# A change to a kernel

A Trainium2 kernel in raw Bass. Each change is traced through the code before it is run; then its result is given, and at the end why.

## The inputs

From the reference program:

~~~python
kernel_name = 'mk_seq_postln_d1_jaxref_r8_22b9d2'
_drawn_inputs = setup_inputs
def setup_inputs(seed: int=0):
    np.random.seed(seed)
    _w = jnp.asarray
    def _L0_attn_setup():
        import jax, jax.numpy as jnp
        import numpy as np
        B, S, E, H = (8, 128, 128, 16)
        EPS = 0.001
        key = jax.random.key(seed)
        ks = jax.random.split(key, 5)
        x = jax.random.normal(ks[0], (B, S, E), dtype=jnp.float32)
        Wq = jax.random.normal(ks[1], (E, E), dtype=jnp.float32) * 0.02
        Wk = jax.random.normal(ks[2], (E, E), dtype=jnp.float32) * 0.02
        Wv = jax.random.normal(ks[3], (E, E), dtype=jnp.float32) * 0.02
        rel_table = jax.random.normal(ks[4], (2 * S - 1, H), dtype=jnp.float32) * 0.02
        gamma = jnp.ones((E,), dtype=jnp.float32)
        beta = jnp.zeros((E,), dtype=jnp.float32)
        return {'x': x, 'Wq': Wq, 'Wk': Wk, 'Wv': Wv, 'rel_table': rel_table, 'gamma': gamma, 'beta': beta}
    _L0_attn_in = _L0_attn_setup()
    def _L0_ffn_setup():
        import jax, jax.numpy as jnp
        import numpy as np
        TOP_K = 4
        key = jax.random.key(seed)
        ks = jax.random.split(key, 5)
        B, T, D = (2, 128, 128)
        P, PD = (32, 32)
        return {'x': jax.random.normal(ks[0], (B, T, D), dtype=jnp.float32), 'hasher_w': jax.random.normal(ks[1], (PD, D), dtype=jnp.float32) * 0.03, 'keys': jax.random.normal(ks[2], (P, PD), dtype=jnp.float32) * 0.1, 'values_down': jax.random.normal(ks[3], (P, D, PD), dtype=jnp.float32) * 0.01, 'values_up': jax.random.normal(ks[4], (P, PD, D), dtype=jnp.float32) * 0.01, 'scale': jnp.full((1,), 0.1, dtype=jnp.float32)}
    _L0_ffn_in = _L0_ffn_setup()
    _d = {'L0_attn_x': _L0_attn_in['x'], 'L0_attn_Wq': _L0_attn_in['Wq'], 'L0_attn_Wk': _L0_attn_in['Wk'], 'L0_attn_Wv': _L0_attn_in['Wv'], 'L0_attn_rel_table': _L0_attn_in['rel_table'], 'L0_attn_gamma': _L0_attn_in['gamma'], 'L0_attn_beta': _L0_attn_in['beta'], 'L0_ffn_hasher_w': _L0_ffn_in['hasher_w'], 'L0_ffn_keys': _L0_ffn_in['keys'], 'L0_ffn_values_down': _L0_ffn_in['values_down'], 'L0_ffn_values_up': _L0_ffn_in['values_up'], 'L0_ffn_scale': _L0_ffn_in['scale']}
    _x0 = _d['L0_attn_x']
    _d['L0_attn_x'] = jax.random.normal(jax.random.fold_in(jax.random.key(seed), 1), (4, 512, 128), dtype=_x0.dtype)
    del _x0
    return _d
def setup_inputs(seed=0):
    import zlib
    import numpy as np
    out = dict(_drawn_inputs(seed))
    spreads = {'L0_attn_gamma': (1.0, 0.2), 'L0_attn_beta': (0.0, 0.1)}
    factors = {'L0_attn_Wq': 8.0,
     'L0_attn_Wk': 8.0,
     'L0_ffn_hasher_w': 42.005,
     'L0_ffn_keys': 41.407,
     'L0_ffn_values_down': 44.173,
     'L0_ffn_values_up': 40.714}
    for name, (base, spread) in spreads.items():
        noise = np.random.default_rng([zlib.crc32(name.encode()), seed]).standard_normal(out[name].shape)
        drawn = base * np.exp(spread * noise) if base else spread * noise
        out[name] = jnp.asarray(drawn.astype(out[name].dtype))
    for name, factor in factors.items():
        out[name] = (out[name] * factor).astype(out[name].dtype)
    return out
~~~

## The kernel

This version passes the check below. Parts that the changes do not touch are left out, as marked.

~~~python
import concourse.bass as bass
from concourse import mybir
from contextlib import ExitStack
def bass_postln_attention_product_key_ffn(nc, x, w_q, w_k, w_v, rel_table, gamma, beta,
                                          hasher_w, keys, values_down, values_up, ffn_scale, out):
    F32, BF16 = mybir.dt.float32, mybir.dt.bfloat16
    ALU, ACT, AX = mybir.AluOpType, mybir.ActivationFunctionType, mybir.AxisListType
    B, S, E = x.shape
    H = rel_table.shape[1]
    D = E // H
    P = 128
    C = S // P
    J = 4
    G = H // J
    U = G * C
    NE, PD = keys.shape
    NJ = P // PD
    FJ = NE // NJ
    PAIRS, HALF_TILE = G // 2, 16
    TOPK = 4
    PARTS = 3
# ... lines 22 to 24 left out
    LEAD = 7
    EARLY = (LEAD - 1) * C
    HPB = S // H
    LAST = rel_table.shape[0] - 1
    NWIN = S
    TILE = 32
    EPS_ATTENTION, EPS_LN = 1e-3, 1e-5
    FILLER, MARK = -3.0e38, 3.0e38
    def constant_from(h):
        return min(max(-(-(LAST - S + HPB + HPB * h) // HPB), 0), H)
    CG = sum(constant_from((g + 1) * J - 1) == 0 for g in range(G))
# ... lines 36 to 39 left out
    with ctx:
# ... lines 41 to 44 left out
        def sem(name):
            return ctx.enter_context(nc.semaphore(name))
        ident, ident_bf = sb("ident", [P, P]), sb("ident_bf", [P, P], BF16)
        minus_half = sb("minus_half", [P, C])
        wq_sb, wk_sb, wv_sb = sb("wq_sb", [P, E]), sb("wk_sb", [P, E]), sb("wv_sb", [P, E])
        gamma_sb, beta_sb = sb("gamma_sb", [P, E]), sb("beta_sb", [P, E])
        hasher_sb, keys_sb, keys_t = sb("hasher_sb", [PD, E]), sb("keys_sb", [NE, PD]), sb("keys_t", [PD, NE])
        sim_w = sb("sim_w", [P, NE])
# ... lines 53 to 55 left out
        rel_win = sb("rel_win", [P, NWIN // P, P])
        rel_t = sb("rel_t", [P, NWIN])
        x_sb = sb("x_sb", [P, B, C, E])
        parts = sb("parts", [P, B, 2, PARTS, S], BF16)
        resid = sb("resid", [P, 2, 2, S])
        v_all = sb("v_all", [P, C, H, B, D])
# ... lines 62 to 64 left out
        shift_parts = sb("shift_parts", [P, P // (J * C), J * C], BF16)
# ... lines 66 to 71 left out
        bias_t = sb("bias_t", [P, 2, S])
        bias_v = sb("bias_v", [P, C, H, B, D])
# ... lines 74 to 78 left out
        x1, x1_t = sb("x1", [P, 2, C, E]), sb("x1_t", [P, S])
        sim, top, taken = sb("sim", [P, C, NE + 8 - TOPK]), sb("top", [P, C, 8]), sb("taken", [P, C, 8])
        sdiff, sexp = sb("sdiff", [P, C, NE]), sb("sexp", [P, C, NE])
        marked, wexp = sb("marked", [P, C, NE + 8 - TOPK]), sb("wexp", [P, C, NE])
        wsum, winv = sb("wsum", [P, C]), sb("winv", [P, C])
        w_tok, w_res = sb("w_tok", [P, C, NE]), sb("w_res", [P, C, NE])
        w_parts, w_t = sb("w_parts", [P, C, PARTS, NE], BF16), sb("w_t", [PARTS * NE, S], BF16)
        spread = sb("spread", [PARTS * NE, FJ, NJ, PD], BF16)
        w_rows = sb("w_rows", [P, FJ, S])
        tanh_sb = sb("tanh_sb", [P, 3, S])
        hid = sb("hid", [P, FJ, S])
        y, y_out = sb("y", [P, C, E]), sb("y_out", [P, C, E])
        st_ps = pb("st_ps", [P, 3, S])
        sm_ps = pb("sm_ps", [P, 2, S])
        ov_ps = pb("ov_ps", [P, S])
        mi_ps = pb("mi_ps", [P, S])
        si_ps = pb("si_ps", [P, S])
        parts_dram = nc.dram_tensor("parts_dram", [B, 2, PARTS * D, H, S], BF16, kind="Internal").ap()
        rel_dram = nc.dram_tensor("rel_dram", [NWIN + P // H, H], F32, kind="Internal").ap()
# ... lines 98 to 104 stand in the diff
        high_made, resid_made, v_copied = sem("high_made"), sem("resid_made"), sem("v_copied")
        first_mid, first_split, mid_made, low_made = sem("first_mid"), sem("first_split"), sem("mid_made"), sem("low_made")
        last_copied, last_resid = sem("last_copied"), sem("last_resid")
        first_written = sem("first_written")
        parts_written = [sem(f"parts_written{b}") for b in range(B)]
        stack_loaded = [sem(f"stack_loaded{g}") for g in range(G)]
        shift_loaded = [sem(f"shift_loaded{g}") for g in range(G)]
        table_mm, table_copied = sem("table_mm"), sem("table_copied")
        bias_mm, bias_copied, bias_turned, bias_kept = (
            sem("bias_mm"), sem("bias_copied"), sem("bias_turned"), sem("bias_kept"))
        scores_ready, probs_ready, pv_done = sem("scores_ready"), sem("probs_ready"), sem("pv_done")
        sm_ready, max_ready = sem("sm_ready"), sem("max_ready")
        shift_chain, shift_split = sem("shift_chain"), sem("shift_split")
        v_ready, o_copied, rsum_ready = sem("v_ready"), sem("o_copied"), sem("rsum_ready")
        xb_ready = sem("xb_ready")
        misc_ready, misc_done, hidden_made = sem("misc_ready"), sem("misc_done"), sem("hidden_made")
        side_ready, side_done = sem("side_ready"), sem("side_done")
        dve_step, pool_step, act_step = sem("dve_step"), sem("pool_step"), sem("act_step")
        spread_made, w_split, w_chain = sem("spread_made"), sem("w_split"), sem("w_chain")
        tail_spread, tail_copied = sem("tail_spread"), sem("tail_copied")
        tail_made, late_step, late_pool = sem("tail_made"), sem("late_step"), sem("late_pool")
        tail_down, tail_normed = sem("tail_down"), sem("tail_normed")
        tail_up, tail_y, half_made = sem("tail_up"), sem("tail_y"), sem("half_made")
        weighed, tail_weighed = sem("weighed"), sem("tail_weighed")
        y_made, y_stored = sem("y_made"), sem("y_stored")
# ... lines 130 to 160 left out
        def here(n, attention, experts, more, late):
            if n in SPREAD and not attention:
                return False
            return (late if n[:2] == "up" else attention if n in OWN else experts) and (more or n != "shift0")
        def jobs_at(kind, u):
            table = {SECOND: SECOND_JOBS, LAST_ONE: LAST_JOBS, TAIL: TAIL_JOBS}.get(kind, JOBS)
            return table.get(u, ([], []))
# ... lines 168 to 203 left out
        POOL_STEPS = ["bias", "aeps", "acentre", "apow", "ascale", "gamma", "resid", "beps", "bcentre", "bpow",
# ... lines 205 to 217 left out
        ACT_TAIL = ["tanh0", "sexp"] + [f"tanh{j}" for j in TAIL_DOWN[1:]]
        def act_at(f, name):
            return f * len(ACT_STEPS) + ((ACT_TAIL if f == B - 1 else ACT_STEPS).index(name) + 1)
        def turned_bank(b):
            return [st_ps[:, 0, :], ov_ps[:, :], sm_ps[:, 0, :], sm_ps[:, 1, :]][b]
        def qk_bank(b, a):
            return [(st_ps[:, 1, :], st_ps[:, 2, :]), (mi_ps[:, :], si_ps[:, :])][b % 2][a]
        def v_bank(b):
            return [st_ps[:, 0, :], ov_ps[:, :]][b % 2]
# ... lines 227 to 233 stand in the diff
            return t == 0
        def apart(engine):
            engine.sem_inc(waits_met, 1)
        def rounds(engine, round_):
            for t, kind in enumerate(KINDS[:-1]):
                round_(t, *kind)
        def half_of(rows, half):
            return rows[half * (S // 2):(half + 1) * (S // 2)].rearrange("(c p) e -> p c e", p=P)
        block = ctx.enter_context(nc.Block())
        @block.sync
        def _(sp):
            def load_slice(t, g):
                if not is0(t):
                    sp.wait_ge(scores_ready, (t - 1) * (J * U) + J * C * (g + 1))
                    apart(sp)
                for a, stack in enumerate((q_stack, k_stack)):
                    rows = [[H * S, PARTS * D], [0, PARTS]] if a == 0 else [[0, PARTS], [H * S, PARTS * D]]
                    src = bass.AP(parts_dram.tensor, (t * 2 + a) * PARTS * D * H * S + g * J * S, rows + [[1, J * S]])
                    sp.dma_start(stack[0:TERMS, g * J:(g + 1) * J, :], src).then_inc(stack_loaded[g], 16)
            def load_shift(t, g):
                sp.wait_ge(misc_done, shift_job(t, g, is_kept))
                sp.dma_start(q_stack[SHIFT_ROW:SHIFT_ROW + PARTS, g * J:(g + 1) * J, :]
                             .rearrange("i h (c q) -> i (h c) q", c=C), shift_rows[:, :]).then_inc(shift_loaded[g], 16)
# ... lines 257 to 269 stand in the diff
                         bass.AP(rel_table.tensor, LAST * H, [[0, NWIN + P // H - LAST - 1], [1, H]])).then_inc(rel_written, 16)
            def load_tables():
                sp.wait_ge(rel_written, 32)
                sp.dma_start(rel_win[:], bass.AP(rel_dram.tensor, 0, [[H, P], [H * P, NWIN // P], [1, P]])) \
                  .then_inc(rel_loaded, 16)
                sp.dma_start(hasher_sb[:], hasher_w).then_inc(keys_loaded, 16)
# ... lines 276 to 283 stand in the diff
                        else:
                            sp.wait_ge(*((high_made, a + 1), (first_mid, a + 1), (first_split, a + 1))[i])
                        rows = parts_dram[b, a, :, heads].rearrange("(i d) h s -> i h d s" if a == 0 else
# ... lines 287 to 292 stand in the diff
            load_slice(0, 0)
            write_parts(0, slice(J, H), parts_written[0])
            sp.wait_ge(parts_written[0], 2 * PARTS * 16)
            for g in range(1, G):
                load_slice(0, g)
            load_shift(0, 0)
            sp.dma_start(gamma_sb[:], bass.AP(gamma.tensor, 0, [[0, P], [1, E]])).then_inc(rows_loaded, 16)
            sp.dma_start(scale_sb[:], bass.AP(ffn_scale.tensor, 0, [[0, P], [1, 1]])).then_inc(rows_loaded, 16)
            write_parts(1, slice(0, H), parts_written[1])
            sp.dma_start(down_sb[:], values_down.rearrange("n d p -> d n p")).then_inc(experts_loaded, 16)
            sp.dma_start(up_sb[:], values_up.rearrange("(j n) p d -> (n p) j d", j=FJ)).then_inc(experts_loaded, 16)
            def round_(t, attention, experts, more, late):
                if attention:
                    if not is0(t):
                        load_slice(t, G - 1)
                    load_shift(t, 1)
                    for b in [1] if t == 0 else range(2, B) if t == 1 else []:
                        sp.wait_ge(parts_written[b], 2 * PARTS * 16)
# ... lines 311 to 313 left out
                    if is0(t):
                        write_parts(2, slice(0, H), parts_written[2])
# ... lines 316 to 327 left out
            def store(f):
                sp.wait_ge(y_made, f + 1)
                apart(sp)
                sp.dma_start(out[f].rearrange("(c p) e -> p c e", p=P), y_out[:]).then_inc(y_stored, 16)
            rounds(sp, round_)
            store(B - 2)
            sp.wait_ge(y_made, B)
            apart(sp)
            sp.dma_start(half_of(out[B - 1], 0), y_out[:, 0:C // 2]).then_inc(y_stored, 16)
            sp.wait_ge(y_stored, 16 * (B + 1) + 1)
        @block.gpsimd
        def _(pool):
            def split_shift(t, g):
                n, m = t * G + g, neg_max[:, g % 2, :]
                pool.wait_ge(max_ready, n * (J * C) + J * C)
                if not (is0(t) and g == 0):
                    pool.wait_ge(misc_ready, shift_job(t, g - 1, is_misc) if g else shift_job(t - 1, G - 1, is_misc))
                    apart(pool)
                nc.gpsimd.tensor_copy(shift_parts[:, 0, :], m).then_inc(shift_chain, 1)
                pool.wait_ge(shift_chain, n * 3 + 1)
                nc.gpsimd.tensor_sub(shift_res[:], m, shift_parts[:, 0, :]).then_inc(shift_chain, 1)
                pool.wait_ge(shift_chain, n * 3 + 2)
                apart(pool)
                nc.gpsimd.tensor_copy(shift_parts[:, 1, :], shift_res[:]).then_inc(shift_chain, 1)
                pool.wait_ge(shift_chain, n * 3 + 3)
                nc.gpsimd.tensor_sub(shift_parts[:, 2, :], shift_res[:], shift_parts[:, 1, :]).then_inc(shift_split, 1)
            def fetch_values(t, g):
# ... lines 355 to 358 left out
                nc.gpsimd.tensor_copy(v_cur[:, :, g * J:(g + 1) * J, first:first + D],
                                      v_all[:, :, g * J:(g + 1) * J, t, :]).then_inc(v_ready, 1)
# ... lines 361 to 393 left out
            def low_parts(b):
                for a in range(2):
                    pool.wait_ge(mid_made, split_count(b, a))
                    nc.gpsimd.tensor_sub(parts[:, b, a, 2, :], resid[:, b % 2, a], parts[:, b, a, 1, :]) \
                        .then_inc(low_made, 1)
            nc.gpsimd.memset(ident[:], 0.0).then_inc(consts_made, 1)
            pool.wait_ge(consts_made, 1)
            nc.gpsimd.affine_select(out=ident[:], in_=ident[:], compare_op=ALU.not_equal, fill=1.0, base=0,
                                    pattern=[[-1, P]], channel_multiplier=1).then_inc(consts_made, 1)
            two_ones = 1.0019378662109375
            pool.wait_ge(consts_made, 2)
            nc.gpsimd.memset(k_stack[64:P].bitcast(F32), two_ones).then_inc(stack_set, 1)
            pool.wait_ge(stack_set, 1)
            nc.gpsimd.memset(v_cur[:], 0.0).then_inc(consts_made, 1)
            nc.gpsimd.memset(minus_half[:], -0.5).then_inc(consts_made, 1)
            nc.gpsimd.memset(sim[:, :, NE:], FILLER)
            nc.gpsimd.memset(taken[:, :, TOPK:], FILLER).then_inc(consts_made, 1)
            nc.gpsimd.memset(shift_parts[:], 0.0).then_inc(consts_made, 1)
            pool.wait_ge(consts_made, 6)
            nc.gpsimd.tensor_copy(ident_bf[:], ident[:]).then_inc(consts_made, 1)
# ... lines 414 to 418 left out
            i.then_inc(consts_made, 1)
# ... lines 420 to 423 left out
            pool.wait_ge(beta_loaded, 16)
# ... lines 425 to 428 left out
            pool.wait_ge(v_copied, B)
            for g in range(G):
                fetch_values(0, g)
            for a in range(2):
                pool.wait_ge(last_copied, a + 1)
                nc.gpsimd.tensor_sub(resid[:, 1, a], resid[:, 1, a], parts[:, B - 1, a, 0, :]).then_inc(last_resid, 1)
# ... lines 435 to 438 left out
            for i in range(PARTS):
                rows = slice(i * NE, (i + 1) * NE)
                pool.wait_ge(consts_made, 8)
                if i:
                    pool.wait_ge(spread_made, i)
                nc.gpsimd.tensor_copy(spread[rows], ident[rows, rows].rearrange("r (j n) -> r j n", j=FJ).unsqueeze(3)
                                      .to_broadcast([NE, FJ, NJ, PD])).then_inc(spread_made, 1)
# ... lines 446 to 499 left out
            nc.gpsimd.tensor_tensor(sdiff[:], sim[:, :, 0:NE], top[:, :, 0:1].to_broadcast([P, C, NE]),
# ... lines 501 to 512 left out
        def _(act):
            def copy(dst, src, scale=1.0):
                return nc.scalar.activation(dst, src, ACT.Copy, scale=scale)
            def middle_parts(b):
                for a in range(2):
                    act.wait_ge(*((last_resid, a + 1) if b == B - 1 else (resid_made, 2 * b + a + 1)))
                    copy(parts[:, b, a, 1, :], resid[:, b % 2, a]).then_inc(mid_made if b else first_mid, 1)
            def x_copy(b):
                act.wait_ge(x_turned, b + 1)
                copy(x_t(b), turned_bank(b)).then_inc(xt_copied, 1)
            def high_parts(b):
# ... lines 524 to 529 stand in the diff
            middle_parts(0)
            x_copy(2)
            x_copy(3)
# ... lines 533 to 550 stand in the diff
                    act.wait_ge(bias_turned, g - CG - 1)
                n = constant_from((g + 1) * J - 1) + 1
                turned = bias_t[:, g % 2, :].rearrange("p (a r) -> p r a", r=H)
                made = bias_banks(g)[0][:, 0:n * HPB].rearrange("p (r a) -> p r a", r=n)
                copy(turned[:, 0:n, :], made)
                copy(turned[:, n:, :], made[:, n - 1:n, :].to_broadcast([P, H - n, HPB])).then_inc(bias_copied, 1)
            def bias_keep(g):
                act.wait_ge(bias_turned, g - CG + 1)
                copy(bias_v[:, :, g * J:(g + 1) * J].rearrange("p c j b d -> p c (j b d)"),
                     bias_banks(g)[1].rearrange("p (c n) -> p c n", c=C)).then_inc(bias_kept, 1)
            def bias_spread():
                act.wait_ge(bias_mm, 1)
                n = CG * J * B * D
                copy(bias_v[:, :, 0:CG * J].rearrange("p c h b d -> p c (h b d)"),
                     st_ps[:, 2, 0:n].unsqueeze(1).to_broadcast([P, C, n])).then_inc(bias_kept, 1)
            def shift_copy(t, g):
                act.wait_ge(misc_ready, shift_job(t, g, is_misc))
                if not (is0(t) and g == 0):
                    act.wait_ge(shift_loaded[(g - 1) % G], 16 * (t if g == 0 else t + 1))
# ... lines 570 to 582 stand in the diff
                n = t * U + u
                act.wait_ge(scores_ready, J * n + j + 1)
                if j == 0 and not (is0(t) and u < 2):
                    act.wait_ge(pv_done, n - 1)
                nc.scalar.activation(probs[:, u % 2, j, :], st_ps[:, score_bank(u * J + j), :], ACT.Exp,
                                     scale=SCORE_SCALE).then_inc(probs_ready, 1)
            def o_copy(t, n, in_round):
                act.wait_ge(pv_done, t * U + 2 * C * (n + 1))
                if not (is0(t) and n == 0):
                    name = f"o{(n - 1) % PAIRS}"
                    act.wait_ge(*((side_ready, job(in_round, name, is_side)) if is_side(name) else
                                  (misc_ready, job(in_round, name, is_misc))))
                copy(o_sb[:], ov_ps[:]).then_inc(o_copied, 1)
            def expert_copy(t, name):
                f = t - 1
                if name == "x1t":
                    act.wait_ge(misc_ready, job(t, name, is_misc))
                    copy(x1_t[:], mi_ps[:]).then_inc(misc_done, 1)
                    return
                if name == "sim":
                    act.wait_ge(misc_ready, job(t, name, is_misc))
                    copy(sim[:, :, 0:NE], mi_ps[:, 0:C * NE].rearrange("p (c n) -> p c n", c=C)).then_inc(misc_done, 1)
                    return
                if name == "wt":
                    act.wait_ge(side_ready, job(t, name, is_side))
                    copy(w_t[:], si_bf[0:PARTS * NE, 0:S]).then_inc(side_done, 1)
                elif name in SPREAD:
# ... lines 610 to 613 left out
                    copy(w_rows[:, j], si_ps[:]).then_inc(side_done, 1)
                else:
                    act.wait_ge(misc_ready, job(t, name, is_misc))
                    j = int(name[4:])
                    nc.scalar.activation(tanh_sb[:, j % 3, :], mi_ps[:], ACT.Tanh, scale=0.5).then_inc(act_step, 1)
            def round_(t, attention, experts, more, late):
                def copies(half):
                    for name in half:
                        if name.startswith("shift") and here(name, attention, experts, more, late):
                            shift_copy(*((t, int(name[5:])) if name != "shift0" else (t + 1, 0)))
                        elif name in ("x1t", "sim", "wt") + SPREAD or name.startswith("down"):
                            if here(name, attention, experts, more, late):
                                expert_copy(t, name)
                for u in range(U):
                    before, behind = jobs_at((attention, experts, more, late), u)
# ... lines 629 to 634 stand in the diff
                        o_copy(t, 0, t)
                    copies(before)
                    if u == 8 and experts:
                        act.wait_ge(pool_step, pool_at(t - 1, "sdiff"))
                        nc.scalar.activation(sexp[:], sdiff[:], ACT.Exp).then_inc(act_step, 1)
                    if attention:
                        exp(t, u, J - 1)
                    copies(behind)
            rounds(act, round_)
# ... lines 644 to 648 left out
            copy(o_sb[:], ov_ps[:]).then_inc(o_copied, 1)
# ... lines 650 to 662 left out
            for n, j in enumerate(TAIL_POOL):
                act.wait_ge(tail_spread, j + 1)
                copy(w_rows[:, j], tail_bank(j)).then_inc(tail_copied, 1)
# ... lines 666 to 669 left out
        def _(dve):
            nc.vector.memset(q_stack[64:P].bitcast(F32), 0.0).then_inc(rows_cleared, 1)
            def resids(b):
                for a in range(2):
                    dve.wait_ge(high_made, 2 * b + a + 1)
                    nc.vector.tensor_sub(resid[:, b % 2, a], qk_bank(b, a), parts[:, b, a, 0, :]).then_inc(resid_made, 1)
            def v_copy(b):
                dve.wait_ge(v_made, b + 1)
                nc.vector.tensor_copy(v_all[:, :, :, b, :].rearrange("p c h d -> p (c h) d"),
                                      v_bank(b).rearrange("p (n d) -> p n d", d=D)).then_inc(v_copied, 1)
            resids(0)
            for a in range(2):
                dve.wait_ge(first_mid, a + 1)
                nc.vector.tensor_sub(parts[:, 0, a, 2, :], resid[:, 0, a], parts[:, 0, a, 1, :]).then_inc(first_split, 1)
# ... lines 684 to 689 left out
            def maximum(t, pos, c):
                n, g = t * U + pos, (pos // J) % G
                dve.wait_ge(sm_ready, C * n + c + 1)
                if pos % J == 0 and c == 0 and not (is0(t) and pos // J < 2):
                    dve.wait_ge(shift_split, t * G + pos // J - 1)
# ... lines 695 to 699 left out
            def attend(t, n, in_round):
# ... lines 701 to 703 left out
                else:
                    dve.wait_ge(misc_ready, job(in_round, name, is_misc))
# ... lines 706 to 715 left out
            def add_bias(f, part):
                heads = slice(part.start // D, part.stop // D)
                dve.wait_ge(side_done if part.start == 0 else misc_done,
                            job(f, "o0", is_side) if part.start == 0 else job(f + 1, f"o{PAIRS - 1}", is_kept))
                nc.vector.tensor_tensor(z[:, :, part].rearrange("p c (h d) -> p c h d", d=D),
                                        attn[:, :, part].rearrange("p c (h d) -> p c h d", d=D),
                                        bias_v[:, :, heads, f, :], ALU.add).then_inc(tail_made, 1)
# ... lines 723 to 773 left out
            def expert_steps(t, u, s, place):
# ... lines 775 to 785 left out
                elif at == place["stats_b"]:
                    dve.wait_ge(pool_step, pool_at(f, "resid"))
# ... lines 788 to 806 left out
            def late_y(f, in_round):
                dve.wait_ge(side_ready, job(in_round, f"up{FJ - 1}", is_side))
                nc.vector.scalar_tensor_tensor(out=flat(y), in0=x1[:, f % 2].rearrange("p c e -> p (c e)"), scalar=2.0, in1=si_ps[:],
                                               op0=ALU.mult, op1=ALU.add).then_inc(side_done, 1)
            def late_stats_of(f, in_round, chunks=range(C)):
                dve.wait_ge(side_done, job(in_round, f"up{FJ - 1}", is_side))
# ... lines 813 to 918 left out
        def _(pe):
            mi_bf, si_bf = mi_ps[:, :].bitcast(BF16), si_ps[:, :].bitcast(BF16)
            pitch = rel_t[:, :].ap[0][0]
# ... lines 922 to 926 left out
            def make_qk(b, a):
                pe.wait_ge(xt_copied, b + 1)
                if b >= 2:
                    pe.wait_ge(high_made, 2 * (b - 2) + a + 1)
                    pe.wait_ge(resid_made, 2 * (b - 2) + a + 1)
                nc.tensor.matmul(qk_bank(b, a), (wq_sb, wk_sb)[a][:], x_t(b), start=True, stop=True).then_inc(qk_made, 1)
            def make_v(b):
                pe.wait_ge(xt_copied, b + 1)
                if b >= 2:
                    pe.wait_ge(v_copied, b - 1)
# ... lines 937 to 940 left out
            def tiled(dst, weights, moving, **flags):
                for n in range(weights.shape[-1] // TILE):
                    i = nc.tensor.matmul(dst[n * TILE:(n + 1) * TILE], weights[:, n * TILE:(n + 1) * TILE], moving,
                                         **flags)
                return i
            def tiled_turn(dst, src, idn):
                for n in range(src.shape[-1] // TILE):
                    i = nc.tensor.transpose(dst[n * TILE:(n + 1) * TILE], src[:, n * TILE:(n + 1) * TILE], idn)
                return i
            def whole(dst, weights, moving, **flags):
                return nc.tensor.matmul(dst, weights, moving, **flags)
            def maximum_scores(t, pos, c, product=tiled):
                n, h = t * U + pos, pos % U
                k = C * n + c
                if pos % J == 0 and c == 0:
                    pe.wait_ge(stack_loaded[pos // J % G], 32 * (t + pos // U) + 32)
                if not (is0(t) and pos == 0 and c < 2):
                    pe.wait_ge(max_ready, k - 1)
                product(sm_ps[:, c % 2, :], q_stack[0:SHIFT_ROW, h, c * P:(c + 1) * P], k_stack[0:SHIFT_ROW, h, :],
                        start=True, stop=True).then_inc(sm_ready, 1)
            def scores(t, u, j):
                n, g, kc, k = t * U + u, u // C, u % C, u * J + j
                if j == 0 and kc == 0:
                    pe.wait_ge(shift_loaded[g], 16 * t + 16)
                if not (is0(t) and k < 3):
                    pe.wait_ge(probs_ready, J * n + j + 1 - scores_since(k))
                tiled(st_ps[:, score_bank(k), :], k_stack[:, g * J + j, kc * P:(kc + 1) * P],
                      q_stack[:, g * J + j, :], start=True, stop=True).then_inc(scores_ready, 1)
# ... lines 969 to 974 stand in the diff
                last = n == B * U - 1
                if not last:
                    pe.wait_ge(probs_ready, J * n + J)
                for j in range(J):
                    if last:
                        pe.wait_ge(probs_ready, J * n + j + 1)
                    i = nc.tensor.matmul(ov_ps[j * TILE:(j + 1) * TILE, :], v_cur[:, kc, g * J + j, :],
                                         probs[:, u % 2, j, :], start=(g % 2 == 0 and kc == 0),
                                         stop=(g % 2 == 1 and kc == C - 1))
                i.then_inc(pv_done, 1)
            def turn(dst, src, idn):
                return nc.tensor.transpose(dst, src, idn)
            def up(f, j, in_round):
                if j == 0:
                    count = job(in_round, f"up{FJ - 1}", is_side) - 1
# ... lines 990 to 992 left out
                for c in range(C):
                    i = tiled(si_ps[:, c * P:(c + 1) * P], hid[:, j, c * P:(c + 1) * P], up_sb[:, j, :],
# ... lines 995 to 1009 left out
            def misc(t, name, kind):
# ... lines 1011 to 1031 left out
                elif name.startswith("shift"):
                    g = int(name[5:])
                    pe.wait_ge(shift_split, (t + 1 if g == 0 else t) * G + g + 1)
                    i = tiled_turn(mi_bf[:, 0:P], shift_parts[:].rearrange("p i n -> p (i n)"), ident_bf[:])
                elif name == "x1t":
                    if t < B:
                        pe.wait_ge(pool_step, pool_at(f, "bscale"))
                    for c in range(C):
                        if t == B:
                            pe.wait_ge(tail_normed, c + 1)
                        i = turn(bank[:, c * P:(c + 1) * P], x1[:, f % 2, c, :], ident[:])
                elif name == "sim":
                    pe.wait_ge(misc_done, job(t, "x1t", is_kept))
                    for c in range(C):
                        i = tiled(bank[:, c * NE:(c + 1) * NE], x1_t[:, c * P:(c + 1) * P], sim_w[:],
                                  start=True, stop=True)
                elif name == "wt":
                    pe.wait_ge(w_split, f + 1)
                    pe.wait_ge(spread_made, PARTS)
                    for c in range(C):
                        i = tiled_turn(si_bf[0:PARTS * NE, c * P:(c + 1) * P],
                                       w_parts[:, c].rearrange("p i n -> p (i n)"), ident_bf[:])
                elif name in SPREAD:
                    pe.wait_ge(side_done, job(t, "wt", is_side))
                    i = spread_weights(bank[:, :], int(name[1:]))
                else:
                    j = int(name[4:])
                    if j == 0:
                        pe.wait_ge(experts_loaded, 32)
                    i = tiled(mi_ps[:], down_sb[:, j * NJ:(j + 1) * NJ, :].rearrange("k n d -> k (n d)"), x1_t[:],
                              start=True, stop=True)
                i.then_inc(ready, 1)
            def spread_weights(bank, j, product=tiled):
                return product(bank, spread[:, j].rearrange("r n p -> r (n p)"), w_t[:], start=True, stop=True)
            early = [divmod(k, C) for k in range(EARLY)]
            def early_maxima(n, most=J * C + 2):
# ... lines 1068 to 1081 stand in the diff
            make_v(1)
# ... lines 1083 to 1148 stand in the diff
                    for name in half:
                        if here(name, *kind):
                            misc(t, name, kind)
                for u in range(U):
                    before, behind = jobs_at(kind, u)
                    todo = maxima_of(t, u, more) if attention else []
                    def maxima(k):
                        for pos_c in todo[k:k + 1] if k < C - 1 else todo[k:]:
                            maximum_scores(t, *pos_c)
                    def score(*heads):
                        for j in heads:
                            if attention:
                                scores(t, u, j)
# ... lines 1162 to 1168 stand in the diff
                    elif u == 0 and experts:
                        values(t - 1, U - 1)
                    maxima(2)
                    jobs(before)
                    score(3)
                    maxima(3)
                    jobs(behind)
            rounds(pe, round_)
            def keep_running(bank, n):
                for _ in range(n):
                    nc.tensor.matmul(bank, ident_bf[:], k_stack[:, 0, :], start=True, stop=True)
            def tail_spreading(j):
                spread_weights(tail_bank(j), j, product=whole).then_inc(tail_spread, 1)
# ... lines 1182 to 1188 left out
            for c in range(C):
                i = turn(mi_ps[:, c * P:(c + 1) * P], o_sb[:, c * P:(c + 1) * P], ident[:])
            i.then_inc(misc_ready, 1)
            for j in range(FJ):
                up(f - 1, j, B)
            keep_running(st_ps[:, 0, :], 8)
# ... lines 1195 to 1246 left out
        args.append(nc.dram_tensor(name, a.shape, _mybir.dt.from_np(a.dtype), kind="ExternalInput").ap())
# ... lines 1248 to 1251 left out
~~~

## The check

Each version is built for the chip and then run in the instruction-level simulator with its race detector on. The run must end, and the outputs must be finite and agree with the reference within bounds. A version can fail by a data race, a semaphore race, a deadlock, NaN or inf, wrong values, a read of memory that it has not written, or a refusal by the build. The simulator fills memory that was never written with NaN and refuses most reads of bytes that still belong to an earlier tile. The race detector takes semaphore waits and drains, with what follows from them, as order. Queue order serves between TensorE's matmuls and transposes, except in the row-tile case below; on another engine it does not order a compute instruction's write after an earlier compute instruction's read, whatever the distance. It also counts as data races, when nothing orders them, two engines on one PSUM bank and 32-partition quadrant, reads included; two matmuls from different row tiles of one tiling mode into one bank and quadrant; and two Pool instructions in which different Q7 cores both read or both write the same 16 partitions, the cores being counted from each operand's start partition. A wait on an engine's compute instruction covers its earlier compute instructions. Most reads of SBUF or PSUM bytes last written under another tensor's name are refused, padding included.

## Change 1, to the kernel above

~~~diff
--- before.py
+++ after.py
@@ -98,7 +98,8 @@
         waits_met = sem("waits_met")
         consts_made, stack_set, rows_cleared = sem("consts_made"), sem("stack_set"), sem("rows_cleared")
         x_loaded = [sem(f"x_loaded{b}") for b in range(B)]
-        proj_loaded, rows_loaded, beta_loaded = sem("proj_loaded"), sem("rows_loaded"), sem("beta_loaded")
+        rows_loaded, beta_loaded = sem("rows_loaded"), sem("beta_loaded")
+        proj_loaded = [sem(f"proj_loaded{n}") for n in "qkv"]
         rel_written, rel_loaded = sem("rel_written"), sem("rel_loaded")
         keys_loaded, experts_loaded = sem("keys_loaded"), sem("experts_loaded")
         x_turned, xt_copied, qk_made, v_made = sem("x_turned"), sem("xt_copied"), sem("qk_made"), sem("v_made")
@@ -227,7 +228,7 @@
         def x_t(b):
             return hid[:, b, :]
         def bias_banks(g):
-            return [(st_ps[:, 0, :], st_ps[:, 2, :]), (st_ps[:, 1, :], st_ps[:, 0, :])][(g - CG) % 2]
+            return st_ps[:, g - CG, :], ov_ps[:, :]
         def split_count(b, a):
             return 2 * (b - 1) + a + 1
         def is0(t):
@@ -257,13 +258,8 @@
             sp.sem_inc(y_stored, 1)
             def load_x(b):
                 sp.dma_start(x_sb[:, b], x[b].rearrange("(c p) e -> p c e", p=P)).then_inc(x_loaded[b], 16)
-            load_x(0)
-            sp.dma_start(wq_sb[:], w_q).then_inc(proj_loaded, 16)
-            load_x(1)
-            sp.dma_start(wk_sb[:], w_k).then_inc(proj_loaded, 16)
-            load_x(2)
-            load_x(3)
-            sp.dma_start(wv_sb[:], w_v).then_inc(proj_loaded, 16)
+            for b in range(B):
+                load_x(b)
             sp.dma_start(beta_sb[:], bass.AP(beta.tensor, 0, [[0, P], [1, E]])).then_inc(beta_loaded, 16)
             sp.dma_start(rel_dram[0:LAST + 1, :], rel_table).then_inc(rel_written, 16)
             sp.dma_start(rel_dram[LAST + 1:, :],
@@ -276,8 +272,6 @@
                 sp.dma_start(keys_sb[:], keys).then_inc(keys_loaded, 16)
             def write_parts(b, heads, written):
                 for i in range(PARTS):
-                    if b == 0 and heads.start == 0 and i == 1:
-                        load_tables()
                     for a in range(2):
                         if b:
                             sp.wait_ge(low_made, split_count(b, a))
@@ -287,6 +281,7 @@
                                                                    "(d i) h s -> i h d s", i=PARTS)
                         sp.dma_start(rows[i], parts[heads.start * D:heads.stop * D, b, a, i]).then_inc(written, 16)
             write_parts(0, slice(0, J), first_written)
+            load_tables()
             sp.wait_ge(first_written, 2 * PARTS * 16)
             sp.wait_ge(stack_set, 1)
             sp.wait_ge(rows_cleared, 1)
@@ -524,6 +519,8 @@
                 for a in range(2):
                     act.wait_ge(qk_made, 2 * b + a + 1)
                     copy(parts[:, b, a, 0, :], qk_bank(b, a)).then_inc(high_made, 1)
+            for dst, src, loaded in ((wq_sb, w_q, proj_loaded[0]), (wk_sb, w_k, proj_loaded[1]), (wv_sb, w_v, proj_loaded[2])):
+                nc.scalar.dma_start(dst[:], src).then_inc(loaded, 16)
             x_copy(0)
             x_copy(1)
             high_parts(0)
@@ -533,18 +530,13 @@
             high_parts(1)
             middle_parts(1)
             high_parts(2)
+            act.wait_ge(table_mm, 1)
+            copy(rel_t[:], mi_ps[:, :]).then_inc(table_copied, 1)
+            act.wait_ge(table_mm, 2)
+            copy(keys_t[:], si_ps[0:PD, 0:NE]).then_inc(table_copied, 1)
             middle_parts(2)
-            act.wait_ge(table_mm, 1)
-            copy(rel_t[:], st_ps[:, 0, :]).then_inc(table_copied, 1)
-            act.wait_ge(table_mm, 2)
-            copy(keys_t[:], st_ps[0:PD, 1, 0:NE]).then_inc(table_copied, 1)
             act.wait_ge(table_mm, 3)
-            copy(sim_w[:], st_ps[:, 2, 0:NE]).then_inc(table_copied, 1)
-            high_parts(B - 1)
-            for a in range(2):
-                act.wait_ge(low_made, split_count(1, a))
-                copy(resid[:, 1, a], qk_bank(B - 1, a)).then_inc(last_copied, 1)
-            middle_parts(B - 1)
+            copy(sim_w[:], si_ps[:, 0:NE]).then_inc(table_copied, 1)
             def bias_copy(g):
                 act.wait_ge(bias_mm, g - CG + 2)
                 if g >= CG + 2:
@@ -570,13 +562,16 @@
                 copy(shift_rows[:, :], mi_bf[0:PARTS * J * C, 0:P]).then_inc(misc_done, 1)
             mi_bf, si_bf = mi_ps[:, :].bitcast(BF16), si_ps[:, :].bitcast(BF16)
             bias_spread()
-            for g in range(CG, G):
+            high_parts(B - 1)
+            for a in range(2):
+                act.wait_ge(low_made, split_count(1, a))
+                copy(resid[:, 1, a], qk_bank(B - 1, a)).then_inc(last_copied, 1)
+            bias_copy(CG)
+            shift_copy(0, 0)
+            for g in range(CG + 1, G):
                 bias_copy(g)
-                if g == CG:
-                    shift_copy(0, 0)
-                if g > CG:
-                    bias_keep(g - 1)
-            bias_keep(G - 1)
+                bias_keep(g - 1)
+            middle_parts(B - 1)
             act.wait_ge(rows_loaded, 32)
             copy(half_scale[:], scale_sb[:], 0.5).then_inc(table_copied, 1)
             def exp(t, u, j):
@@ -629,6 +624,8 @@
                     if attention:
                         for j in range(J - 1):
                             exp(t, u, j)
+                    if u == 0 and is0(t):
+                        bias_keep(G - 1)
                     if u == 0 and experts:
                         o_copy(t - 1, PAIRS - 1, t - 1)
                     if u == 2 * C and attention:
@@ -969,6 +966,8 @@
             def values(t, u):
                 n, g, kc = t * U + u, u // C, u % C
                 if kc == 0:
+                    if is0(t) and g == 0:
+                        pe.wait_ge(bias_kept, G - CG + 1)
                     pe.wait_ge(v_ready, t * G + g + 1)
                     if g % 2 == 0 and not (is0(t) and g == 0):
                         pe.wait_ge(o_copied, t * PAIRS + g // 2)
@@ -1068,14 +1067,32 @@
                 for _ in range(n):
                     if early and EARLY - len(early) < most:
                         maximum_scores(0, *early.pop(0), product=whole)
+            def bias_turn(g):
+                pe.wait_ge(bias_copied, g - CG + 1)
+                pe.wait_ge(v_copied, B) if g == CG else pe.wait_ge(bias_kept, g - CG + 1)
+                for c in range(C):
+                    i = turn(bias_banks(g)[1][:, c * P:(c + 1) * P], bias_t[:, g % 2, c * P:(c + 1) * P], ident[:])
+                i.then_inc(bias_turned, 1)
+            def bias_product(g, kc):
+                n = constant_from((g + 1) * J - 1) + 1
+                for j in range(J):
+                    h = g * J + j
+                    window = bass.AP(rel_t, S - 1 - HPB * h + (P // H) * kc, [[pitch, P], [HPB, n], [-1, HPB]])
+                    i = nc.tensor.matmul(bias_banks(g)[0][j * TILE:(j + 1) * TILE, 0:n * HPB],
+                                         v_all[:, kc, h].rearrange("p b d -> p (b d)"), window,
+                                         start=(kc == 0), stop=(kc == C - 1))
+                if kc == C - 1:
+                    i.then_inc(bias_mm, 1)
             pe.wait_ge(consts_made, 2)
             turn_x(0)
             turn_x(1)
-            pe.wait_ge(proj_loaded, 48)
+            pe.wait_ge(proj_loaded[0], 16)
             make_qk(0, 0)
+            pe.wait_ge(proj_loaded[1], 16)
             make_qk(0, 1)
             turn_x(2)
             turn_x(3)
+            pe.wait_ge(proj_loaded[2], 16)
             make_v(0)
             make_qk(1, 0)
             make_qk(1, 1)
@@ -1083,66 +1100,56 @@
             make_qk(2, 0)
             make_qk(2, 1)
             make_v(2)
+            pe.wait_ge(high_made, 4)
+            pe.wait_ge(resid_made, 4)
+            pe.wait_ge(rel_loaded, 16)
+            for n in range(NWIN // P):
+                i = turn(mi_ps[:, n * P:(n + 1) * P], rel_win[:, n, :], ident[:])
+            i.then_inc(table_mm, 1)
             make_v(3)
+            pe.wait_ge(keys_loaded, 32)
+            turn(si_ps[0:PD, 0:NE], keys_sb[:], ident[0:NE, 0:NE]).then_inc(table_mm, 1)
             pe.wait_ge(xt_copied, B)
             early_maxima(2)
-            pe.wait_ge(rel_loaded, 16)
-            pe.wait_ge(v_copied, 3)
-            for n in range(NWIN // P):
-                i = turn(st_ps[:, 0, n * P:(n + 1) * P], rel_win[:, n, :], ident[:])
-            i.then_inc(table_mm, 1)
-            pe.wait_ge(keys_loaded, 32)
+            pe.wait_ge(table_copied, 2)
+            nc.tensor.matmul(si_ps[:, 0:NE], hasher_sb[:], keys_t[:], start=True, stop=True).then_inc(table_mm, 1)
+            early_maxima(2)
+            pe.wait_ge(v_copied, B)
             pe.wait_ge(high_made, 6)
             pe.wait_ge(resid_made, 6)
-            early_maxima(1)
-            turn(st_ps[0:PD, 1, 0:NE], keys_sb[:], ident[0:NE, 0:NE]).then_inc(table_mm, 1)
-            early_maxima(1)
-            pe.wait_ge(table_copied, 2)
-            nc.tensor.matmul(st_ps[:, 2, 0:NE], hasher_sb[:], keys_t[:], start=True, stop=True).then_inc(table_mm, 1)
-            make_qk(B - 1, 0)
-            early_maxima(1)
-            make_qk(B - 1, 1)
-            early_maxima(1)
-            pe.wait_ge(table_copied, 3)
-            pe.wait_ge(v_copied, B)
             for kc in range(C):
                 i = nc.tensor.matmul(st_ps[:, 2, 0:CG * J * B * D], rel_t[:, LAST:LAST + P],
                                      v_all[:, kc, 0:CG * J].rearrange("p h b d -> p (h b d)"),
                                      start=(kc == 0), stop=(kc == C - 1))
                 early_maxima(1 + kc % 2)
             i.then_inc(bias_mm, 1)
-            def bias_turn(g):
-                pe.wait_ge(bias_copied, g - CG + 1)
-                pe.wait_ge(bias_kept, g - CG + 1) if g == CG else pe.wait_ge(bias_copied, 2)
-                for c in range(C):
-                    i = turn(bias_banks(g)[1][:, c * P:(c + 1) * P], bias_t[:, g % 2, c * P:(c + 1) * P], ident[:])
-                i.then_inc(bias_turned, 1)
-            for g in range(CG, G):
-                if g >= CG + 2:
-                    pe.wait_ge(bias_copied, g - CG - 1)
-                n = constant_from((g + 1) * J - 1) + 1
-                for kc in range(C):
-                    for j in range(J):
-                        h = g * J + j
-                        window = bass.AP(rel_t, S - 1 - HPB * h + (P // H) * kc, [[pitch, P], [HPB, n], [-1, HPB]])
-                        i = nc.tensor.matmul(bias_banks(g)[0][j * TILE:(j + 1) * TILE, 0:n * HPB],
-                                             v_all[:, kc, h].rearrange("p b d -> p (b d)"), window, start=(kc == 0), stop=(kc == C - 1))
-                    if kc == C - 1:
-                        i.then_inc(bias_mm, 1)
-                    early_maxima(1, J * C + 2 if g == CG else EARLY)
-                if g == CG:
-                    early_maxima(EARLY)
-                    pe.wait_ge(last_copied, 2)
-                    pe.wait_ge(consts_made, 8)
-                    pe.wait_ge(shift_split, 1)
-                    turn(mi_bf[:, 0:P], shift_parts[:].rearrange("p i n -> p (i n)"), ident_bf[:]) \
-                        .then_inc(misc_ready, 1)
-                if g > CG:
-                    bias_turn(g - 1)
-                    early_maxima(2, EARLY)
-            bias_turn(G - 1)
+            make_qk(B - 1, 0)
+            early_maxima(1)
+            pe.wait_ge(table_copied, 3)
+            make_qk(B - 1, 1)
+            early_maxima(1)
+            for kc in range(C):
+                bias_product(CG, kc)
+                early_maxima(2, J * C + 2)
+            early_maxima(EARLY)
+            bias_product(CG + 1, 0)
+            bias_product(CG + 1, 1)
+            pe.wait_ge(last_copied, 2)
+            pe.wait_ge(consts_made, 8)
+            pe.wait_ge(shift_split, 1)
+            turn(mi_bf[:, 0:P], shift_parts[:].rearrange("p i n -> p (i n)"), ident_bf[:]).then_inc(misc_ready, 1)
+            early_maxima(2, EARLY)
+            bias_product(CG + 1, 2)
+            early_maxima(1, EARLY)
+            bias_product(CG + 1, 3)
+            early_maxima(1, EARLY)
+            bias_turn(CG)
+            pe.wait_ge(bias_kept, 1)
+            for kc in range(C):
+                bias_product(G - 1, kc)
+                early_maxima(1, EARLY)
+            bias_turn(G - 2)
             early_maxima(EARLY, EARLY)
-            pe.wait_ge(bias_kept, G - CG + 1)
             def round_(t, attention, experts, more, late):
                 kind = (attention, experts, more, late)
                 def jobs(half):
@@ -1162,7 +1169,11 @@
                     spread = not any(here(n, *kind) and n[:2] in ("do", "up") for n in jobs_at(kind, u - 1)[1])
                     score(*range(1 + spread))
                     maxima(0)
+                    if is0(t) and u == 0:
+                        pe.wait_ge(bias_copied, G - CG)
                     score(*range(1 + spread, 3))
+                    if is0(t) and u == 0:
+                        bias_turn(G - 1)
                     maxima(1)
                     if u and attention:
                         values(t, u - 1)
~~~

### Trace

1. The diff, in order.
   - Semaphores: `proj_loaded` becomes three semaphores, one per weight.
   - `bias_banks(g)` becomes `st_ps[:, g - CG, :], ov_ps[:, :]`.
   - SP: the weight loads leave, and `load_tables()` moves after the first `write_parts`.
   - ACT: three weight DMAs enter. The rel and key tables are copied from `mi_ps` and `si_ps`. The last batch's `high_parts`, copies and `middle_parts` move later. `bias_keep(G - 1)` moves into round 0, u = 0.
   - PE: `values` gains a `bias_kept` wait. `bias_turn` moves up, `bias_product` becomes a helper, and the set-up order is rewritten with literal groups. `bias_turn(G - 1)` moves into round 0.

2. Constants. B=4, S=512, E=128, H=16, so D=8, C=4, J=4, G=4, HPB=32. `rel_table` is drawn in the attention set-up with its own S=128, so it has 255 rows and LAST=254. `constant_from(h)` is the ceiling of (254-512+32+32h)/32, clamped to 0..16.
   - h=3: -130/32 gives -4, clamped to 0.
   - h=7: -2/32 gives 0.
   - h=11: 126/32 gives 4.
   - h=15: 254/32 gives 8.

   So CG=2, and the non-constant groups are 2 and 3 only. A cross-check from the window: for h=7 its lowest column is 511-224-31=256, at or past LAST, which is constant. For h=8 it is 224, which is not. Therefore CG+1 = G-1 = 3 and G-2 = CG = 2.

3. Weight loads. `nc.scalar.dma_start(dst[:], src)` writes `wq_sb`, `wk_sb` and `wv_sb`, each with its own semaphore raised by 16. PE waits for `proj_loaded[0]` before `make_qk(0, 0)`, `[1]` before `make_qk(0, 1)` and `[2]` before `make_v(0)`. The Trainium skill's DMA page says that only the full 16 means the data has landed, and that is what is waited for. Closed.

4. Table banks. The rel turn writes `mi_ps` after `high_made` 4 and `resid_made` 4, which cover both readers of batch 1's q/k banks. The key turn writes `si_ps` after the same waits and `keys_loaded` 32. ACT copies them as `table_copied` 1 and 2, and PE waits for 2 before the `sim_w` product reuses `si_ps`. `make_qk(B - 1, 0)` into `mi_ps` comes after `table_copied` 2. `make_qk(B - 1, 1)` into `si_ps` comes after `table_copied` 3. These banks close.

5. Constant bias. PE writes `st_ps[:, 2, 0:256]` after `high_made` 6 and `resid_made` 6, which release batch 2's q/k banks 1 and 2. `v_copied` 4 releases `ov_ps` and covers `v_all`. `bias_mm` becomes 1. ACT's `bias_spread` waits for 1 and raises `bias_kept` to 1.

6. The new product sequence on PE, with CG=2:
   - `bias_product(CG, 0..3)`: group 2, `st_ps` bank 0, `bias_mm` 2.
   - `bias_product(CG + 1, 0..3)`: group 3, bank 1, `bias_mm` 3.
   - `bias_turn(CG)`: waits `bias_copied` 1, writes `ov_ps`, `bias_turned` 1.
   - `pe.wait_ge(bias_kept, 1)`.
   - `for kc in range(C): bias_product(G - 1, kc)`: group 3 again, bank 1 again, starting with `start=True` at kc=0; `bias_mm` 4.
   - `bias_turn(G - 2)`: group 2 again, `ov_ps` again, `bias_turned` 2.

   The sequence issues two groups twice.

7. Is the second write of bank 1 held until ACT has read the first? ACT's `bias_copy(3)` waits `act.wait_ge(bias_mm, g - CG + 2)`, that is 3, then reads `bias_banks(3)[0]`, bank 1, with two activations; the second raises `bias_copied` to 2. Before the repeated product PE has asked only for `bias_copied` ≥ 1, from group 2, and `bias_kept` ≥ 1, which `bias_spread` already supplied. ACT runs `bias_spread` before `bias_copy(2)`, so that wait adds nothing. Neither wait covers `bias_copy(3)`. The `early_maxima` calls wait for DVE's `max_ready`, and DVE does not wait for this copy in the printed `maximum`. The first product releases the ACT read, and nothing printed orders the second product with it.

8. Equal data would not rescue the access. The repeated product has the same operands, but it is a TensorE write beside a ScalarE read on one bank and the same quadrants. The Trainium skill's PSUM page says such an overlap raises `PSUM_COLLISION` and can give wrong reads. The race detector also needs order, and equality is not order.

9. `ov_ps` next. ACT's `bias_keep(2)` waits `bias_turned` ≥ 1 and reads `ov_ps`, raising `bias_kept` to 2. PE's second `bias_turn(2)` takes the `g == CG` arm: `bias_copied` ≥ 1 and `v_copied` ≥ 4, both already met. It does not wait for `bias_kept` 2. This is a second unordered PE write against an ACT read.

10. The last keep. `bias_keep(3)` waits `bias_turned` ≥ 2. The duplicate turn of group 2 supplies count 2; the real `bias_turn(3)` in round 0 makes 3. So ACT may read `ov_ps` while holding group 2's transpose, or while group 3's is being written. Group 3's bias can be wrong. Its turn does wait for `bias_kept` 2, so only this last read is released one turn early. PE increments in program order, so this is not two engines competing for one count.

11. Does anything hang before these accesses? PE reaches the repeated product after `shift_split` 1, the shift turn and `bias_copied` 1. ACT's path to `bias_copy(2)` needs `bias_mm` 2 and the low parts of batch 1, both produced earlier. One order matters: `middle_parts(B - 1)` now follows `shift_copy(0, 0)`, which needs Pool's first `split_shift`. If Pool ran `low_parts(B - 1)` before that split, there would be a cycle. Pool's calls there are left out, so this cannot be settled. The printed `last_resid` subtractions need only `last_copied`, which ACT gives before the shift copy. `values` waits `bias_kept` 3, and the supply is the spread, keep 2 and keep 3, so that count is reachable; the extra increments block no `wait_ge`.

12. Legality: transposes are fp32 from SBUF into PSUM, the copies are 4-byte, and the weight DMAs are plain HWDGE. Nothing printed is refused.

13. Ranking. The earliest fault is the repeated group-3 product into `st_ps` bank 1, unordered with ACT's `bias_copy(3)`. The repeated turn into `ov_ps` against `bias_keep(2)` follows, then the keep of group 3 released one turn early. The missing order in the first does not depend on timing. A hidden Pool order could produce a cycle instead, but no printed line shows one. The forecast is a data race on PSUM.

Verdict before the run: it fails with a data race (chance of passing: 5 in 100).

### Result

The version failed with a data race.

~~~text
PsumBankConflict: PSUM bank conflict (core 0): Activation READ(st_ps) and the earlier PE WRITE(st_ps) both use PSUM bank 1, partitions 0-31, and nothing orders them: the earlier instruction is PE instruction #110 and engine Activation is only synchronized with PE instructions through #104.
Prior Instruction I-2738 :  PE Matmult wait:S[bias_kept]>=1 out=[dt.float32@st_ps_set+512:[[1536, 32], [1, 288]]] in=[dt.float32@rel_t_set+127:[[512, 128], [32, 9], [-1, 32]], dt.float32@v_all_set+384:[[2048, 128], [1, 32]]] start_tensor_calc=True stop_tensor_calc=False tile_size=(128, 32) tile_position=(0, 0) 
Current Instruction I-797 : ACT Activation wait:S[bias_mm]>=3 out=[dt.float32@bias_t_set+512:[[1024, 128], [1, 9], [16, 32]]] in=[dt.float32@st_ps_set+512:[[1536, 128], [1, 288]], 0, 1, 0] func=ActivationFunctionType.Copy 
~~~

## Trying a fix

Steps 6 and 7 found this fault: PE #110, the repeated `bias_product(G - 1, 0)` holding only `bias_kept` >= 1, rewrites bank 1 beside the ACT read on `bias_mm` >= 3, which covers PE through #104. The duplicates must go, and round 0's first two scores need `bias_copied` 2.

~~~diff
--- before.py
+++ after.py
@@ -1145,9 +1145,4 @@
             early_maxima(1, EARLY)
             bias_turn(CG)
-            pe.wait_ge(bias_kept, 1)
-            for kc in range(C):
-                bias_product(G - 1, kc)
-                early_maxima(1, EARLY)
-            bias_turn(G - 2)
             early_maxima(EARLY, EARLY)
             def round_(t, attention, experts, more, late):
@@ -1168,8 +1163,8 @@
                                 scores(t, u, j)
                     spread = not any(here(n, *kind) and n[:2] in ("do", "up") for n in jobs_at(kind, u - 1)[1])
+                    if is0(t) and u == 0:
+                        pe.wait_ge(bias_copied, G - CG)
                     score(*range(1 + spread))
                     maxima(0)
-                    if is0(t) and u == 0:
-                        pe.wait_ge(bias_copied, G - CG)
                     score(*range(1 + spread, 3))
                     if is0(t) and u == 0:
~~~

Each group is now multiplied and turned once, so `bias_mm` ends at 3, `bias_turned` at 2 and `bias_kept` at 3. `bias_copied` 2 covers ACT's reads of all three `st_ps` banks before the first score. The run reached ACT's copy of group 3, so the first shift split did not block. Left-out Pool order after it and a hidden second race remain the risks; a pass is likely. Chance of passing: 85 in 100.

The patched version passed the check.

The run confirms that no checked fault remains (not run on a chip). The patch cures the fault and gives up the duplicate work. The maxima that were interleaved in that work are still issued, by the `early_maxima(EARLY, EARLY)` that follows `bias_turn(CG)`. The claim that "round 0's first two scores need `bias_copied` 2" guesses at the left-out `score_bank`: j=0 likely enters bank 0, released by `bias_copied` 1, so its hold is extra order. Holding back j=1 alone would likely do. No run tested the second hunk alone.

## Why change 1 failed

The deciding rule, from the check and the Trainium skill's PSUM page, is that two engines on one PSUM bank and quadrant need an order between them. Before the change, `for g in range(CG, G)` issued each group once, and `bias_kept` ≥ `G - CG + 1` stood ahead of round 0's scores. A chip would be harmed if the two accesses overlap: `PSUM_COLLISION` and possibly wrong data, even with equal values (not run).

The trace in hindsight. Steps 6 and 7 decided it, and they hold. Step 12 is too wide: the shift turn is a bf16 transpose into `mi_bf`, `shift_copy` reads bf16 from it, and `high_parts` writes bf16 in SBUF. Nothing was refused, so this does not touch the verdict.

Steps 9 and 10 named the repeated turn and the early `bias_keep(3)`. The patched version has neither, and no run reported them.

One gap: in round 0, u=0, `jobs_at(kind, -1)` is empty unless a left-out job table has a key -1, so `spread` is true and scores j=0 and 1 precede `bias_copied` ≥ 2 in the failing version. Score 1 likely enters bank 1; `score_bank` is left out. The repeated turn and product did not wait for `bias_copy(3)` either. The patched version asks for `bias_copied` ≥ 2 before both scores.

Step 11's Pool order rested on left-out lines. The failing run had already brought ACT to `bias_copy(3)`, past `shift_copy(0, 0)`, and the patched version ran to its end, so that order makes no deadlock.

To carry over. When a loop over groups is unrolled with mixed names such as `CG + 1` and `G - 1`, evaluate each name and count how often each group is issued, then check that every restart of its PSUM bank waits for the copy its earlier product released.
